# A change to a kernel

A Trainium2 kernel in raw Bass. Each change is traced through the code before it is run; then its result is given, and at the end why.

## The inputs

From the reference program:

~~~python
kernel_name = 'mk_lm_tower_d1_tok_ids256_r4_a6d926'
~~~

The reference program's inputs, by name, type and shape:

~~~text
x: int32 [8, 512]
mask_BSS_b0_1: bool [8, 512, 512]
fside_BSS_rel_dist: float32 [8, 512, 512]
L0_tok_atom_embed: float32 [100, 64]
L0_tok_neighbor_embed: float32 [100, 64]
L0_tok_w_rd: float32 [64]
L0_tok_w1: float32 [128, 64]
L0_tok_b1: float32 [64]
L0_tok_gamma: float32 [64]
L0_tok_beta: float32 [64]
L0_tok_w2: float32 [64, 64]
L0_tok_b2: float32 [64]
L0_attn_Wq_comp: float32 [64, 64]
L0_attn_Wkv_comp: float32 [64, 64]
L0_attn_Wqc: float32 [64, 48]
L0_attn_Wqr: float32 [64, 16]
L0_attn_Wkc: float32 [64, 48]
L0_attn_Wkr: float32 [64, 16]
L0_attn_Wv: float32 [64, 64]
L0_ffn_Wq_pk: float32 [64, 512]
L0_ffn_pk_keys: float32 [2, 64, 8, 32]
L0_ffn_Wq: float32 [64, 512]
L0_ffn_keys_table: float32 [32768, 64]
L0_ffn_values_table: float32 [32768, 64]
L0_ffn_Wo: float32 [512, 64]
~~~

## The kernel

This version passes the check below. Parts that the changes do not touch are left out, as marked.

~~~python
import concourse.bass as bass
from concourse import mybir
from contextlib import ExitStack
F32 = mybir.dt.float32
BF16 = mybir.dt.bfloat16
U32 = mybir.dt.uint32
U8 = mybir.dt.uint8
ALU = mybir.AluOpType
ACT = mybir.ActivationFunctionType
AX = mybir.AxisListType
P = 128
NB, T, D = 8, 512, 64
NT = T // P
H = 8
DH = 2
GH = H - DH
NK = 64
TOPK = 16
LANES = 2 * H
SLOTS = 4
EPS = 1e-5
LOW = -3.0e38
# ... lines 23 to 31 stand in the diff
        self.uses, self.at = {}, {}
        self.full_sem, self.free_sem, self.banks = full, free, banks
        for step, bank in plan:
            self.at[step] = (bank, self.uses.get(bank, 0))
            self.uses[bank] = self.uses.get(bank, 0) + 1
    def bank(self, step):
        return self.banks[self.at[step][0]]
    def full(self, step):
        return self.full_sem[self.at[step][0]]
    def free(self, step):
        return self.free_sem[self.at[step][0]]
    def wait_full(self, eng, b, step):
        bank, n = self.at[step]
        eng.wait_ge(self.full_sem[bank], b * self.uses[bank] + n + 1)
    def wait_free(self, eng, b, step):
        bank, n = self.at[step]
        eng.wait_ge(self.free_sem[bank], b * self.uses[bank] + n + 1)
    def wait_room(self, eng, b, step):
        bank, n = self.at[step]
        if n:
            eng.wait_ge(self.free_sem[bank], b * self.uses[bank] + n)
# ... lines 53 to 87 stand in the diff
def tower(nc, d, out):
    ctx = ExitStack()
    with ctx:
        def sb(name, shape, dt=F32):
            return ctx.enter_context(nc.sbuf_tensor(name, shape, dt))
        def sem(name):
            return ctx.enter_context(nc.semaphore(name))
# ... lines 95 to 102 left out
        rel = sb("rel", [P, NT, T])
        adj = sb("adj", [P, NT, T], U8)
        emb = sb("emb", [P, NT, 2 * D])
        wide = sb("wide", [P, NT, T])
# ... lines 107 to 111 left out
        hid = sb("hid", [P, NT, D])
        sq = sb("sq", [P, NT, D])
        gate = sb("gate", [P, NT, D])
        stat = sb("stat", [P, 4, NT])
        tok = sb("tok", [P, NT, D])
        lnT = sb("lnT", [D, T])
        actT = lnT[:, :]
        qT = sb("qT", [D, T])
        kT = sb("kT", [D, T])
        val = sb("val", [P, NT, D])
        sim = sb("sim", [P, NT, LANES * NK])
        prob = [sb(f"prob{i}", [P, T]) for i in range(2)]
        ropeA, ropeB = prob[0][0:D, :], prob[1][0:D, :]
# ... lines 125 to 131 stand in the diff
        cand = sb("cand", [P, H, NC])
        candi = sb("candi", [P, H, NC])
        fin = sb("fin", [P, H, TOPK])
# ... lines 135 to 137 left out
        fsum = sb("fsum", [P, 2, H])
        ident16 = sb("ident16", [P, P], BF16)
        spread = sb("spread", [P, NCHUNK, P], BF16)
# ... lines 141 to 163 stand in the diff
        names = ["T", "M", "S0", "S1", "O", "L", "D", "A"]
        banks = {n: ctx.enter_context(nc.psum_tensor(n, [P, 512], F32)) for n in names}
        front = Phase(FRONT, {n: sem("front_full_" + n) for n in names[:5]},
                      {n: sem("front_free_" + n) for n in names[:5]}, banks)
        back = Phase(BACK, {n: sem("back_full_" + n) for n in names[:5]},
# ... lines 169 to 176 stand in the diff
        blocks_in = [sem(f"blocks_in{i}") for i in range(RING)]
        block_used = sem("block_used")
        weights_in, rel_in, adj_in, ids_in = sem("weights_in"), sem("rel_in"), sem("adj_in"), sem("ids_in")
        emb_in = sem("emb_in")
# ... lines 181 to 185 left out
        qk_ready = sem("qk_ready")
        front_max, front_norm = sem("front_max"), sem("front_norm")
        back_max, back_norm = sem("back_max"), sem("back_norm")
        fin_ready, fin_exp = sem("fin_ready"), sem("fin_exp")
# ... lines 190 to 199 stand in the diff
        block = ctx.enter_context(nc.Block())
        order = ["ident", "noteye"] + [n for n in w if n not in ("ident", "noteye")]
# ... lines 202 to 208 left out
        def is_last(c):
# ... lines 210 to 226 stand in the diff
                one = bass.ds(b, 1)
                sp.dma_start(out[one, :, :].rearrange("b (t p) n -> p (b t) n", p=P), y[:, :, :]).then_inc(y_out, 16)
# ... lines 229 to 250 left out
        def _(pool):
            def gather_embeddings(b):
                pool.wait_ge(ids_in, b * 16 + 16)
                if not is_first(b):
                    front.wait_full(pool, b - 1, "nbr")
                    front.wait_full(pool, b - 1, "emb")
                hold(pool, pool_holds)
                for t in range(NT):
# ... lines 259 to 264 stand in the diff
                    pool.wait_ge(slot_free, c * TILES + g + 1)
                    hold(pool, pool_holds)
                    at = (h - DH) * TOPK
                    for s in range(TOPK):
                        pool.indirect_dma_start(rows[:, g % SLOTS, s, :], None, d["table"],
# ... lines 270 to 276 stand in the diff
        def _(pe):
            mm = nc.tensor.matmul
            def transposes(ph, b, step, parts, width):
                ph.wait_room(pe, b, step)
                if width < P:
                    hold(pe, pe_holds)
# ... lines 283 to 289 stand in the diff
                        ph.wait_free(pe, b, f"k{h}")
                    step = f"S{h},{i}"
                    ph.wait_room(pe, b, step)
# ... lines 293 to 307 left out
                for n, (h, i) in enumerate(order):
                    if i == 0 and h:
                        output(h - 1)
                    if n + 1 < len(order):
# ... lines 312 to 351 stand in the diff
                    hold(pe, pe_holds)
                    mm(front.bank(step)[0:D, :], w[lhs][lo:lo + D, :], compT[lo:lo + D, :], start=True, stop=True).then_inc(front.full(step), 1)
                front.wait_room(pe, b, "v")
                hold(pe, pe_holds)
# ... lines 356 to 375 stand in the diff
                    for s in range(2):
                        front.wait_room(pe, b, f"sim{t},{s}")
                        for g in range(2):
                            m = 2 * s + g
# ... lines 380 to 389 stand in the diff
                    back.wait_room(pe, c, f"{what}{h}")
                    if what == "q":
                        hold(pe, pe_holds)
                        mm(back.bank(f"q{h}")[0:D, :], w["wq"][:, h * D:(h + 1) * D], lnT_cur[:, :], start=True, stop=True).then_inc(back.full(f"q{h}"), 1)
                        return
                    if is_last(c) and h >= DH:
                        pe.wait_ge(slot_free, c * TILES + (h - DH + 1) * NT + SLOTS)
# ... lines 397 to 429 stand in the diff
                    v = n - 2
# ... lines 431 to 434 left out
                    if n < DH * NCHUNK:
                        dense.wait_room(pe, c, f"L{hd},{m}")
                        for i in range(3):
                            last = mm(dense.bank(f"L{hd},{m}")[:, :], spread[:, m, :], parts[i][:, hd, :], start=(i == 0), stop=(i == 2))
# ... lines 439 to 453 left out
                    if n < DH * NCHUNK:
                        dense.wait_room(pe, c, f"D{hd},{m}")
                        mm(dense.bank(f"D{hd},{m}")[:, :], spread[:, m, :], stairT[:, hd, :], start=True, stop=True).then_inc(dense.full(f"D{hd},{m}"), 1)
# ... lines 457 to 471 stand in the diff
        def _(act):
            fn = nc.scalar.activation
            def copy(ph, b, step, dst, src, scale=1.0):
                ph.wait_full(act, b, step)
                fn(dst, src, ACT.Copy, scale=scale).then_inc(ph.free(step), 1)
            def rstd(b, n):
                act.wait_ge(var_ready, b * 3 + n + 1)
# ... lines 479 to 485 stand in the diff
                    if n >= 2:
                        ph.wait_full(act, b, "P%d,%d" % order[n - 2])
                    act.wait_ge(norm_max, b * len(order) + n + 1)
                    m = (i + 1) * P
# ... lines 490 to 498 stand in the diff
                exps(0)
                yield
                for n, (h, i) in enumerate(order):
# ... lines 502 to 509 left out
                    copy(ph, b, step, probT[:, 0:i + 1, i * P:(i + 1) * P],
# ... lines 511 to 558 stand in the diff
                    v = n - 2
                    headed = v > 0 and v % NCHUNK == 0
                    done = v // NCHUNK - 1
                    if headed:
                        copy(dense, c, f"acc{done}", kvT[:, :], dense.bank(f"acc{done}")[:, :])
                    if n < DH * NCHUNK:
                        if n >= 3:
                            act.wait_ge(block_used, c * DH * NCHUNK + n - 2)
                        dense.wait_full(act, c, f"L{hd},{m}")
                        fn(dprob[n % 3][:, :], dense.bank(f"L{hd},{m}")[:, :], ACT.Exp).then_inc(dense.free(f"L{hd},{m}"), 1)
                    if headed:
                        dense.wait_full(act, c, f"kv{done}")
                        if not is_first(c):
                            act.wait_ge(kv_ready, c)
                        for t in range(NT):
                            last = fn(kv[:, t, done, :], dense.bank(f"kv{done}")[:, t * P:(t + 1) * P], ACT.Copy, scale=inv[:, t, done:done + 1])
                        last.then_inc(dense.free(f"kv{done}"), 1)
                    yield
            def keep_kv(c):
                act.wait_ge(slot_free, c * TILES + TILES + SLOTS)
                dense.wait_free(act, c, f"kv{DH - 1}")
                if not is_first(c):
                    back.wait_full(act, c - 1, "out")
# ... lines 582 to 607 stand in the diff
            V = nc.vector
            steps = [0]
            def mark(ins):
                steps[0] += 1
                ins.then_inc(vec, 1)
                return steps[0]
            def wait(n):
                dve.wait_ge(vec, n)
            def done(ins):
                wait(mark(ins))
# ... lines 618 to 628 left out
            def normalise(b, n, src, dst):
                done(V.tensor_reduce(stat[:, 0, :], src, AX.X, ALU.add))
                done(V.tensor_scalar(stat[:, 0, :], stat[:, 0, :], 1.0 / D, None, ALU.mult))
                done(V.tensor_tensor(dst, src, over(stat[:, 0, :], D), ALU.subtract))
# ... lines 633 to 638 stand in the diff
                def maxima(n):
                    h, i = order[n]
                    step = f"S{h},{i}"
                    S = ph.bank(step)
# ... lines 643 to 648 left out
                for n, (h, i) in enumerate(order):
# ... lines 650 to 653 left out
                    ph.wait_free(dve, b, f"S{h},{i}")
                    j = i % 2
# ... lines 656 to 661 stand in the diff
                for t in range(NT):
                    own = rel[:, t, t * P:(t + 1) * P]
                    n = mark(V.tensor_tensor(own, own, w["noteye"][:, :], ALU.mult))
                wait(n)
# ... lines 666 to 693 stand in the diff
                    V.tensor_tensor(ropeA[:, :], front.bank(a)[0:D, :], w[cos][:, :], ALU.mult).then_inc(front.free(a), 1)
                    front.wait_full(dve, b, s)
                    V.tensor_tensor(ropeB[:, :], front.bank(s)[0:D, :], w[sin][:, :], ALU.mult).then_inc(front.free(s), 1)
                    front.wait_free(dve, b, a)
                    front.wait_free(dve, b, s)
                    if dst is qT:
# ... lines 700 to 721 stand in the diff
                def index8(lanes, src, vals, inds, lo, m):
# ... lines 723 to 733 left out
                S, B, I = (lambda r: sim[:, t, r * NK:(r + 1) * NK]), (lambda r: best[:, r, :]), (lambda r: besti[:, r, :])
# ... lines 735 to 779 left out
                for hd in range(DH):
                    for a in range(TOPK):
                        mark(V.tensor_scalar(hots[hd][:, a, 0:NK], w["key_iota"][:, 0:NK], bestf[:, hd, a:a + 1], stair[:, hd, a:a + 1],
                                             ALU.is_equal, ALU.mult))
                        last = V.tensor_scalar(hots[hd][:, a, NK:P], w["key_iota"][:, NK:P], bestf[:, H + hd, a:a + 1], float(TOPK - a),
                                               ALU.is_equal, ALU.mult)
# ... lines 786 to 794 stand in the diff
                    done(V.tensor_tensor(lane, lane, candi[:, h:h + 2, :].unsqueeze(2).to_broadcast([P, 2, TOPK, NC]), ALU.mult))
                    done(V.tensor_reduce(bestf[:, h:h + 2, :].rearrange("p h s -> p (h s)"), hot[:, :, :], AX.X, ALU.add))
# ... lines 797 to 816 stand in the diff
                        hd, m = divmod(n - 1, NCHUNK)
                        at = dprob[(n - 1) % 3]
                        dense.wait_full(dve, c, f"D{hd},{m}")
                        dense.wait_free(dve, c, f"L{hd},{m}")
                        V.scalar_tensor_tensor(at[:, :], dense.bank(f"D{hd},{m}")[:, :], float(TOPK) + 0.5, at[:, :],
                                               ALU.is_gt, ALU.mult).then_inc(dense.free(f"D{hd},{m}"), 1)
                    yield 0
            def combine(c, g, between):
# ... lines 825 to 830 left out
                between()
# ... lines 832 to 851 stand in the diff
                    if need[0] is not None and g >= need[0]:
                        need[0] = next(others, None)
                for g in range(TILES):
                    def between():
                        for _ in range(pace(g)):
                            step(g)
                    combine(c, g, between)
                while need[0] is not None:
                    step(TILES)
                section_end()
            def run(*parts):
                for part in parts:
                    yield 0
# ... lines 865 to 881 stand in the diff
            mark(V.tensor_copy(ident16[:, :], w["ident"][:, :]))
            wide_spread = spread[:, :, :].rearrange("p m (j i) -> p (m j) i", i=NK)
            mark(V.tensor_copy(wide_spread[0:NK, :, :], w["ident"][0:NK, 0:NK].unsqueeze(1).to_broadcast([NK, NK, NK])))
            mark(V.tensor_copy(wide_spread[NK:P, :, :], over(w["ident"][NK:P, NK:P], NK)))
# ... lines 886 to 911 left out
    keys = np.zeros((4, P, 4, NK), f)
# ... lines 913 to 942 left out
~~~

## The check

Each version is built for the chip and then run in the instruction-level simulator with its race detector on. The run must end, and the outputs must be finite and agree with the reference within bounds. A version can fail by a data race, a semaphore race, a deadlock, NaN or inf, wrong values, a read of memory that it has not written, or a refusal by the build. The simulator fills memory that was never written with NaN and refuses most reads of bytes that still belong to an earlier tile. The race detector takes semaphore waits and drains, with what follows from them, as order. Queue order serves between TensorE's matmuls and transposes, except in the row-tile case below; on another engine it does not order a compute instruction's write after an earlier compute instruction's read, whatever the distance. It also counts as data races, when nothing orders them, two engines on one PSUM bank and 32-partition quadrant, reads included; two matmuls from different row tiles of one tiling mode into one bank and quadrant; and two Pool instructions in which different Q7 cores both read or both write the same 16 partitions, the cores being counted from each operand's start partition. A wait on an engine's compute instruction covers its earlier compute instructions. Most reads of SBUF or PSUM bytes last written under another tensor's name are refused, padding included.

## Change 1, to the kernel above

~~~diff
--- before.py
+++ after.py
@@ -23,9 +23,14 @@
 STAIR = [(0, 1, 16), (1, 1, 8), (2, 2, 5), (4, 4, 3), (8, 8, 1)]
 NCHUNK = NK * NK // P
 GROUP = 4
-RING = 4
+RING = 2
+HOTS_AT = 5
+TOP_STEPS = HOTS_AT + DH + GH // 2 + 1
+FRONT_DENSE = (1, 2)
+BACK_TOPS = (3, 2)
 PACE_LAST = 9
-PACE = [9, 9, 9, 6]
+PACE_FIRST = 7
+PACE = [9, 9, 9, 9]
 NC = sum(na * nb for _, na, nb in STAIR)
 class Phase:
     def __init__(self, plan, full, free, banks):
@@ -53,35 +58,37 @@
     def wait_all_free(self, eng, b):
         for bank, k in self.uses.items():
             eng.wait_ge(self.free_sem[bank], b * k + k)
-def attention_plan(heads, projected):
-    plan = []
-    for h in range(heads):
-        if projected:
-            plan += [(f"q{h}", "M"), (f"k{h}", "M")]
+def attention_plan():
+    plan = [("q0", "M"), ("k0", "M")]
+    for h in range(H):
         plan += [(f"S{h},{i}", f"S{i % 2}") for i in range(NT)]
         plan += [(f"P{h},{i}", "T") for i in range(NT)]
-        plan += [(f"o{h}", "O")]
+        if h + 1 < H:
+            plan += [(f"q{h + 1}", "M"), (f"k{h + 1}", "M")]
+        plan += [(f"o{h}", "M")]
     return plan
 FRONT = ([("rel0", "T"), ("rel1", "M"), ("rel2", "S0"), ("rel3", "S1"),
-          ("nbr", "O"), ("emb", "T"), ("h", "M"), ("silu", "T"), ("tok", "O"), ("ln1", "T"),
+          ("emb", "T"), ("nbr", "O"), ("h", "M"), ("silu", "T"), ("tok", "O"), ("ln1", "T"),
           ("comp", "M"), ("qA", "S0"), ("qB", "S1"), ("kA", "O"), ("kB", "M"), ("v", "T")]
-         + attention_plan(1, False) + [("att", "M"), ("ln2", "T")]
+         + [(f"S0,{i}", f"S{i % 2}") for i in range(NT)] + [(f"P0,{i}", "T") for i in range(NT)]
+         + [("o0", "O"), ("att", "M"), ("ln2", "T")]
          + [(f"qpk{m}", bank) for m, bank in enumerate(["M", "S0", "S1", "O"])]
          + [(f"sim{t},{s}", ["T", "M", "S0", "S1", "O"][(2 * t + s) % 5]) for t in range(NT) for s in range(2)])
-BACK = attention_plan(H, True) + [("out", "M")]
+BACK = attention_plan() + [("out", "O")]
 DENSE = [use for d in range(DH) for use in
          [(f"{x}{d},{m}", x) for m in range(NCHUNK) for x in ("L", "D")] + [(f"acc{d}", "A"), (f"kv{d}", "A")]]
-RANKS = [("stair0", "T"), ("log0", "M"), ("stair1", "S0"), ("log1", "S1")]
-def merge(a, b):
+RANKS = [("stair0", "L"), ("stair1", "D")] + [(f"log{t}", "A") for t in range(NT)]
+def merge(a, b, na=1, nb=1):
     ends = object()
-    turn, other = [a, next(a)], [b, next(b)]
-    while turn is not None:
-        yield turn[1]
-        turn[1] = next(turn[0], ends)
-        if turn[1] is ends:
-            turn, other = other, None
-        elif other is not None:
-            turn, other = other, turn
+    parts = [[a, next(a), na], [b, next(b), nb]]
+    while parts:
+        for part in list(parts):
+            for _ in range(part[2]):
+                yield part[1]
+                part[1] = next(part[0], ends)
+                if part[1] is ends:
+                    parts.remove(part)
+                    break
 def drain(steps):
     for _ in steps:
         pass
@@ -125,7 +132,7 @@
         negmax = sb("negmax", [P, 2])
         psum = sb("psum", [P, 2])
         pinv = sb("pinv", [P, 2])
-        oT = sim[0:D, :, :].rearrange("p t (a n) -> p (t a) n", n=T)
+        oT = sb("oT", [D, T])
         best = sb("best", [P, LANES, TOPK])
         besti = sb("besti", [P, LANES, TOPK], U32)
         bestf = sb("bestf", [P, LANES, TOPK])
@@ -141,23 +148,22 @@
         logs = sb("logs", [P, DH, 2, NK])
         picked = sb("picked", [P, DH, NC])
         stair = sb("stair", [P, DH, TOPK])
-        hots = [wide[:, 2 * d:2 * d + 2, :].rearrange("p a n -> p (a n)").bitcast(BF16).rearrange("p (a n) -> p a n", n=P)
+        hots = [rel[:, 2 * d:2 * d + 2, :].rearrange("p a n -> p (a n)").bitcast(BF16).rearrange("p (a n) -> p a n", n=P)
                 for d in range(DH)]
         stairT = sb("stairT", [P, DH, T], BF16)
         parts = [sb(f"part{i}", [P, DH, T], BF16) for i in range(3)]
-        rest = [prob[1], prob[0]]
         dprob = [sb(f"dprob{i}", [P, T]) for i in range(3)]
+        rest = dprob[0][:, 0:DH * P].rearrange("p (h n) -> p h n", h=DH)
         kvT = sb("kvT", [P, T])
         block_rows = sb("block_rows", [P, RING, GROUP, 2 * D])
         inv = sb("inv", [P, NT, DH])
-        new_inv = sb("new_inv", [P, NT, DH])
         idx = sb("idx", [P, NT, GH * TOPK], U32)
         wgt = sb("wgt", [P, NT, GH * TOPK])
         rows = sb("rows", [P, SLOTS, TOPK, 2 * D])
         kv = sb("kv", [P, NT, H, 2 * D])
         kv_cur = sb("kv_cur", [P, NT, H, 2 * D])
-        lnT_cur = sb("lnT_cur", [D, T])
-        tok_cur = sb("tok_cur", [P, NT, D])
+        lnT_mid, lnT_cur = sb("lnT_mid", [D, T]), sb("lnT_cur", [D, T])
+        tok_mid, tok_cur = sb("tok_mid", [P, NT, D]), sb("tok_cur", [P, NT, D])
         khT = [sb(f"khT{i}", [D, T]) for i in range(2)]
         qhT = [sb(f"qhT{i}", [D, T]) for i in range(2)]
         y = sb("y", [P, NT, D])
@@ -169,8 +175,8 @@
                      {n: sem("back_free_" + n) for n in names[:5]}, banks)
         dense = Phase(DENSE, {n: sem("dense_full_" + n) for n in names[5:]},
                       {n: sem("dense_free_" + n) for n in names[5:]}, banks)
-        ranks = Phase(RANKS, {n: sem("ranks_full_" + n) for n in names[:4]},
-                      {n: sem("ranks_free_" + n) for n in names[:4]}, banks)
+        ranks = Phase(RANKS, {n: sem("ranks_full_" + n) for n in names[5:]},
+                      {n: sem("ranks_free_" + n) for n in names[5:]}, banks)
         spread_ready = sem("spread_ready")
         hot_ready, hot_used = sem("hot_ready"), sem("hot_used")
         high_done, mid_done, parts_ready = sem("high_done"), sem("mid_done"), sem("parts_ready")
@@ -190,10 +196,11 @@
         idx_ready = sem("idx_ready")
         slot_free = sem("slot_free")
         rows_in = [sem(f"rows_in{i}") for i in range(SLOTS)]
-        cur_ready = sem("cur_ready")
+        mid_ready, cur_ready = sem("mid_ready"), sem("cur_ready")
+        tok_ready = sem("tok_ready")
         kv_ready = sem("kv_ready")
         y_out = sem("y_out")
-        pe_holds, pool_holds, dve_holds = sem("pe_holds"), sem("pool_holds"), sem("dve_holds")
+        pe_holds, pool_holds, dve_holds, sp_holds = sem("pe_holds"), sem("pool_holds"), sem("dve_holds"), sem("sp_holds")
         vec = sem("vec")
         NW = 16 * len(w)
         TILES = NT * GH
@@ -210,17 +217,25 @@
             return isinstance(c, int) and c == NB - 1
         def is_first(b):
             return isinstance(b, int) and b == 0
+        def logs_of(t):
+            return ranks.bank(f"log{t}")[:, 0:DH * P].rearrange("p (h n) -> p h n", h=DH)
+        def all_tiles(steps, b):
+            for t in range(NT):
+                yield from steps(b, t)
         def hold(eng, own):
             eng.sem_inc(own, 1)
         @block.sync
         def _(sp):
             def load(b):
+                one = bass.ds(b, 1)
                 if not is_first(b):
                     front.wait_full(sp, b - 1, "rel3")
                     sp.wait_ge(emb_in, (b - 1) * 64 + 64)
-                one = bass.ds(b, 1)
                 sp.dma_start(ids[:, :], d["x"][one, :, :].rearrange("b p t -> p (b t)")).then_inc(ids_in, 16)
                 sp.dma_start(adj[:, :, :], d["adj"][one, :, :].rearrange("b (t p) j -> p (b t) j", p=P)).then_inc(adj_in, 16)
+                if not is_first(b):
+                    sp.wait_ge(hot_used, b * NT * DH)
+                    hold(sp, sp_holds)
                 sp.dma_start(rel[:, :, :], d["rel"][one, :, :].rearrange("b (t p) j -> p (b t) j", p=P)).then_inc(rel_in, 16)
             def store(b):
                 back.wait_free(sp, b, "out")
@@ -259,6 +274,8 @@
                     pool.indirect_dma_start(emb[:, t, :], None, d["embed"], bass.IndirectOffsetOnAxis(ids[:, t:t + 1], 0)).then_inc(emb_in, 16)
             def gather_rows(c):
                 for g in range(TILES):
+                    if g == 1 and not is_last(c):
+                        gather_embeddings(c + 1)
                     t, h = place(c, g)
                     if h % 2 == 0:
                         pool.wait_ge(idx_ready, (c * NT + t) * (GH // 2) + (h - DH) // 2 + 1)
@@ -270,7 +287,6 @@
                                                 bass.IndirectOffsetOnAxis(idx[:, t, at + s:at + s + 1], 0)).then_inc(rows_in[g % SLOTS], 16)
             gather_embeddings(0)
             with pool.Fori(0, NB - 1) as c:
-                gather_embeddings(c + 1)
                 gather_rows(c)
             gather_rows(NB - 1)
         @block.tensor
@@ -283,7 +299,7 @@
                 for t, a in enumerate(parts):
                     last = nc.tensor.transpose(ph.bank(step)[0:width, t * P:(t + 1) * P], a, w["ident"][:, :])
                 last.then_inc(ph.full(step), 1)
-            def attend(ph, b, heads, fetch, queries, keys, values, norm):
+            def attend(ph, b, heads, fetch, queries, keys, values, norm, project=None):
                 order = [(h, i) for h in range(heads) for i in range(NT)]
                 def scores(h, i):
                     if i == 0 and fetch is not None:
@@ -312,40 +328,53 @@
                         scores(*order[n + 1])
                     if h + 1 < heads and i in (1, 2):
                         fetch(h + 1, "qk"[i - 1])
+                    if i == 1 and h and project is not None:
+                        project(h - 1)
                     yield
                     pe.wait_ge(norm, b * len(order) + n + 1)
                     transposes(ph, b, f"P{h},{i}", [prob[i % 2][:, k * P:(k + 1) * P] for k in range(i + 1)], P)
                     yield
                 output(heads - 1)
+                yield
             def run_front(b):
+                yield
                 pe.wait_ge(rel_masked, b + 1)
                 for j in range(NT):
                     transposes(front, b, f"rel{j}", [rel[:, t, j * P:(j + 1) * P] for t in range(NT)], P)
                 pe.wait_ge(emb_in, b * 64 + 64)
                 transposes(front, b, "emb", [emb[:, t, :] for t in range(NT)], P)
+                yield
                 for j in range(NT):
                     front.wait_free(pe, b, f"rel{j}")
                 for j in range(NT):
                     last = mm(front.bank("nbr")[:, :], emb[:, j, :], relT[:, j, :], start=(j == 0), stop=(j == NT - 1))
                 last.then_inc(front.full("nbr"), 1)
+                yield
                 front.wait_free(pe, b, "emb")
                 front.wait_free(pe, b, "nbr")
                 front.wait_room(pe, b, "h")
                 for t in range(NT):
                     last = mm(front.bank("h")[:, t * D:(t + 1) * D], xT[:, t * P:(t + 1) * P], w["w1"][:, :], start=True, stop=True)
                 last.then_inc(front.full("h"), 1)
+                for _ in range(5):
+                    yield
                 pe.wait_ge(silu_ready, b + 1)
                 transposes(front, b, "silu", [hid[:, t, :] for t in range(NT)], D)
+                yield
                 front.wait_free(pe, b, "silu")
                 front.wait_room(pe, b, "tok")
                 for t in range(NT):
                     last = mm(front.bank("tok")[:, t * D:(t + 1) * D], actT[:, t * P:(t + 1) * P], w["w2"][:, :], start=True, stop=True)
                 last.then_inc(front.full("tok"), 1)
+                yield
+                yield
                 pe.wait_ge(ln_ready, b * 2 + 1)
                 transposes(front, b, "ln1", [hid[:, t, :] for t in range(NT)], D)
+                yield
                 front.wait_free(pe, b, "ln1")
                 front.wait_room(pe, b, "comp")
                 mm(front.bank("comp")[:, :], w["wcomp"][:, :], lnT[:, :], start=True, stop=True).then_inc(front.full("comp"), 1)
+                yield
                 front.wait_free(pe, b, "comp")
                 for step, lhs, lo in (("qA", "wq_a", 0), ("qB", "wq_b", 0), ("kA", "wk_a", D), ("kB", "wk_b", D)):
                     front.wait_room(pe, b, step)
@@ -356,20 +385,26 @@
                 for t in range(NT):
                     last = mm(front.bank("v")[:, t * D:(t + 1) * D], compT[D:P, t * P:(t + 1) * P], w["wv"][D:P, :], start=True, stop=True)
                 last.then_inc(front.full("v"), 1)
+                yield
+                yield
                 pe.wait_ge(qk_ready, b + 1)
                 front.wait_free(pe, b, "v")
-                drain(attend(front, b, 1, None, lambda h: qT, lambda h: kT, lambda h, k: val[:, k, :], front_norm))
+                yield from attend(front, b, 1, None, lambda h: qT, lambda h: kT, lambda h, k: val[:, k, :], front_norm)
                 front.wait_free(pe, b, "o0")
                 front.wait_room(pe, b, "att")
                 for t in range(NT):
-                    last = mm(front.bank("att")[:, t * D:(t + 1) * D], oT[:, 0, t * P:(t + 1) * P], w["ident"][0:D, 0:D], start=True, stop=True)
+                    last = mm(front.bank("att")[:, t * D:(t + 1) * D], oT[:, t * P:(t + 1) * P], w["ident"][0:D, 0:D], start=True, stop=True)
                 last.then_inc(front.full("att"), 1)
+                yield
+                yield
                 pe.wait_ge(ln_ready, b * 2 + 2)
                 transposes(front, b, "ln2", [hid[:, t, :] for t in range(NT)], D)
+                yield
                 front.wait_free(pe, b, "ln2")
                 for m in range(4):
                     front.wait_room(pe, b, f"qpk{m}")
                     mm(front.bank(f"qpk{m}")[:, :], w["wpk"][:, m * P:(m + 1) * P], lnT[:, :], start=True, stop=True).then_inc(front.full(f"qpk{m}"), 1)
+                yield
                 for m in range(4):
                     front.wait_free(pe, b, f"qpk{m}")
                 for t in range(NT):
@@ -380,10 +415,13 @@
                             last = mm(front.bank(f"sim{t},{s}")[:, g * 256:(g + 1) * 256], qpkT[:, m, t * P:(t + 1) * P],
                                       w["keys"][:, m * 256:(m + 1) * 256], start=True, stop=True)
                         last.then_inc(front.full(f"sim{t},{s}"), 1)
+                    yield
                 front.wait_all_free(pe, b)
             def run_back(c):
                 src = kv if is_last(c) else kv_cur
                 pe.wait_ge(cur_ready, c + 1)
+                pe.wait_ge(tok_ready, c + 1)
+                mm(back.bank("out")[:, 0:NT * D], w["ident"][:, :], tok_cur[:, :, :].rearrange("p t n -> p (t n)"), start=True, stop=False)
                 if not is_last(c):
                     pe.wait_ge(kv_ready, c + 1)
                 def fetch(h, what):
@@ -397,33 +435,40 @@
                     elif is_last(c):
                         dense.wait_free(pe, c, f"kv{h}")
                     transposes(back, c, f"k{h}", [src[:, t, h, :] for t in range(NT)], P)
-                yield from attend(back, c, H, fetch, lambda h: qhT[h % 2], lambda h: khT[h % 2], lambda h, k: src[:, k, h, D:2 * D], back_norm)
-                back.wait_free(pe, c, f"o{H - 1}")
-                back.wait_room(pe, c, "out")
-                for t in range(NT):
-                    for h in range(H):
-                        last = mm(back.bank("out")[:, t * D:(t + 1) * D], oT[:, h, t * P:(t + 1) * P], w["wo"][:, h * D:(h + 1) * D],
-                                  start=(h == 0), stop=(h == H - 1))
-                last.then_inc(back.full("out"), 1)
+                def project(h):
+                    back.wait_free(pe, c, f"o{h}")
+                    for t in range(NT):
+                        last = mm(back.bank("out")[:, t * D:(t + 1) * D], oT[:, t * P:(t + 1) * P], w["wo"][:, h * D:(h + 1) * D],
+                                  start=False, stop=(h == H - 1))
+                    if h == H - 1:
+                        last.then_inc(back.full("out"), 1)
+                yield from attend(back, c, H, fetch, lambda h: qhT[h % 2], lambda h: khT[h % 2], lambda h, k: src[:, k, h, D:2 * D], back_norm, project)
+                project(H - 1)
                 back.wait_all_free(pe, c)
-            def run_ranks(b):
-                for t in range(NT):
-                    for hd in range(DH):
+            def run_ranks(b, t):
+                for k in range(TOP_STEPS):
+                    if HOTS_AT <= k - 1 < HOTS_AT + DH:
+                        hd = k - 1 - HOTS_AT
+                        if hd == 0:
+                            ranks.wait_room(pe, b, f"log{t}")
                         pe.wait_ge(hot_ready, b * NT * DH + t * DH + hd + 1)
-                        last = nc.tensor.transpose(ranks.bank(f"log{hd}")[:, t * P:(t + 1) * P],
+                        last = nc.tensor.transpose(ranks.bank(f"log{t}")[:, hd * P:(hd + 1) * P],
                                                    logs[:, hd, :, :].rearrange("p s k -> p (s k)"), w["ident"][:, :])
-                        if t == NT - 1:
-                            last.then_inc(ranks.full(f"log{hd}"), 1)
+                        if hd == DH - 1:
+                            last.then_inc(ranks.full(f"log{t}"), 1)
                         for a in range(TOPK):
                             last = mm(ranks.bank(f"stair{hd}")[:, t * P:(t + 1) * P], hots[hd][:, a, :], ident16[:, :],
                                       start=(a == 0), stop=(a == TOPK - 1))
                         last.then_inc(hot_used, 1)
-                pe.wait_ge(hot_used, b * NT * DH + NT * DH)
-                for hd in range(DH):
-                    pe.sem_inc(ranks.full(f"stair{hd}"), 1)
-                ranks.wait_all_free(pe, b)
+                    if t == NT - 1 and k == HOTS_AT + DH + 1:
+                        pe.wait_ge(hot_used, b * NT * DH + NT * DH)
+                        for hd in range(DH):
+                            pe.sem_inc(ranks.full(f"stair{hd}"), 1)
+                    if t == NT - 1 and k == TOP_STEPS - 1:
+                        ranks.wait_all_free(pe, b)
+                    yield
             def run_dense(c):
-                pe.wait_ge(parts_ready, c * DH + DH)
+                pe.wait_ge(parts_ready, c * NT + NT)
                 LOADS = NCHUNK // GROUP
                 for n in range(DH * NCHUNK + 3):
                     hd, m = divmod(n, NCHUNK)
@@ -457,15 +502,13 @@
                     yield
                 dense.wait_all_free(pe, c)
             pe.wait_ge(weights_in, NW)
-            run_front(0)
-            run_ranks(0)
-            drain(run_dense(0))
-            run_front(1)
-            run_ranks(1)
+            drain(run_front(0))
+            drain(all_tiles(run_ranks, 0))
+            drain(merge(run_front(1), run_dense(0), *FRONT_DENSE))
+            drain(all_tiles(run_ranks, 1))
             with pe.Fori(1, NB - 1) as c:
-                drain(merge(run_back(c - 1), run_dense(c)))
-                run_front(c + 1)
-                run_ranks(c + 1)
+                drain(merge(run_front(c + 1), run_dense(c), *FRONT_DENSE))
+                drain(merge(run_back(c - 1), all_tiles(run_ranks, c + 1), *BACK_TOPS))
             drain(merge(run_back(NB - 2), run_dense(NB - 1)))
             drain(run_back(NB - 1))
         @block.scalar
@@ -479,7 +522,7 @@
                 fn(stat[:, 2, :], stat[:, 1, :], ACT.Ln).then_inc(log_done, 1)
                 act.wait_ge(log_done, b * 3 + n + 1)
                 fn(stat[:, 3, :], stat[:, 2, :], ACT.Exp, scale=-0.5).then_inc(rstd_ready, 1)
-            def attend(ph, b, heads, fetch, norm_max, scored):
+            def attend(ph, b, heads, fetch, norm_max):
                 order = [(h, i) for h in range(heads) for i in range(NT)]
                 def exps(n):
                     h, i = order[n]
@@ -490,9 +533,7 @@
                     fn(prob[i % 2][:, 0:m], ph.bank(f"S{h},{i}")[:, 0:m], ACT.Exp, bias=negmax[:, i % 2:i % 2 + 1],
                        accum_out=psum[:, i % 2:i % 2 + 1]).then_inc(ph.free(f"S{h},{i}"), 1)
                 def output(h):
-                    if h == 0 and scored is not None:
-                        act.wait_ge(idx_ready, scored)
-                    copy(ph, b, f"o{h}", oT[:, h, :], ph.bank(f"o{h}")[0:D, :])
+                    copy(ph, b, f"o{h}", oT[:, :], ph.bank(f"o{h}")[0:D, :])
                 if fetch is not None:
                     fetch(0, "q")
                     fetch(0, "k")
@@ -511,48 +552,79 @@
                          ph.bank(step)[:, 0:(i + 1) * P].rearrange("p (k q) -> p k q", q=P))
                     yield
                 output(heads - 1)
+                yield
             def run_front(b):
+                yield
                 for j in range(NT):
                     copy(front, b, f"rel{j}", relT[:, j, :], front.bank(f"rel{j}")[:, :])
                 copy(front, b, "emb", xT[0:D, :], front.bank("emb")[0:D, :])
+                yield
                 copy(front, b, "nbr", xT[D:P, :], front.bank("nbr")[D:P, :], scale=w["wrd"][D:P, 0:1])
+                yield
+                yield
                 rstd(b, 0)
+                yield
                 act.wait_ge(gate_in, b + 1)
                 fn(gate[:, :, :], hid[:, :, :], ACT.Exp, scale=-1.0).then_inc(gate_exp, 1)
+                yield
+                yield
+                yield
                 copy(front, b, "silu", actT[:, :], front.bank("silu")[0:D, :])
+                yield
+                yield
                 rstd(b, 1)
+                yield
                 copy(front, b, "ln1", lnT[:, :], front.bank("ln1")[0:D, :])
+                yield
                 copy(front, b, "comp", compT[:, :], front.bank("comp")[:, :])
+                yield
                 copy(front, b, "v", val[:, :, :], front.bank("v")[:, 0:NT * D].rearrange("p (t n) -> p t n", n=D))
-                drain(attend(front, b, 1, None, front_max, None if is_first(b) else b * NT * (GH // 2)))
+                yield
+                yield
+                yield from attend(front, b, 1, None, front_max)
+                yield
                 rstd(b, 2)
+                yield
                 copy(front, b, "ln2", lnT[:, :], front.bank("ln2")[0:D, :])
+                yield
                 for m in range(4):
                     copy(front, b, f"qpk{m}", qpkT[:, m, :], front.bank(f"qpk{m}")[:, :])
+                yield
                 for t in range(NT):
                     for s in range(2):
                         copy(front, b, f"sim{t},{s}", sim[:, t, s * 512:(s + 1) * 512], front.bank(f"sim{t},{s}")[:, :])
-            def fin_exps(b, t):
-                act.wait_ge(fin_ready, b * NT + t + 1)
-                fn(fin[:, :, :], fin[:, :, :], ACT.Exp).then_inc(fin_exp, 1)
+                    yield
+            def run_ranks(b, t):
+                for k in range(TOP_STEPS):
+                    if k == HOTS_AT + 1:
+                        act.wait_ge(fin_ready, b * NT + t + 1)
+                        fn(fin[:, :, :], fin[:, :, :], ACT.Exp).then_inc(fin_exp, 1)
+                    here = slice(t * P, (t + 1) * P)
+                    if k == HOTS_AT + DH + 1:
+                        ranks.wait_full(act, b, f"log{t}")
+                        fn(parts[0][:, :, here], logs_of(t), ACT.Copy).then_inc(high_done, 1)
+                    if k == HOTS_AT + DH + 2:
+                        ranks.wait_free(act, b, f"log{t}")
+                        fn(parts[1][:, :, here], rest[:, :, :], ACT.Copy).then_inc(mid_done, 1)
+                        if t == NT - 1:
+                            for hd in range(DH):
+                                copy(ranks, b, f"stair{hd}", stairT[:, hd, :], ranks.bank(f"stair{hd}")[:, :])
+                    yield
             def keep(c):
+                if not is_first(c):
+                    act.wait_ge(mid_ready, c)
+                    fn(lnT_cur[:, :], lnT_mid[:, :], ACT.Copy).then_inc(cur_ready, 1)
+                    act.wait_ge(cur_ready, c)
                 front.wait_free(act, c, "ln2")
-                fn(lnT_cur[:, :], lnT[:, :], ACT.Copy).then_inc(cur_ready, 1)
+                fn(lnT_mid[:, :], lnT[:, :], ACT.Copy).then_inc(mid_ready, 1)
+                act.wait_ge(mid_ready, c + 1)
             def run_back(c):
                 def fetch(h, what):
                     if what == "q":
                         copy(back, c, f"q{h}", qhT[h % 2][:, :], back.bank(f"q{h}")[0:D, :], scale=D ** -0.5)
                     else:
                         copy(back, c, f"k{h}", khT[h % 2][:, :], back.bank(f"k{h}")[0:D, :])
-                yield from attend(back, c, H, fetch, back_max, (c + 1) * NT * (GH // 2))
-            def run_ranks(b):
-                for hd in range(DH):
-                    copy(ranks, b, f"stair{hd}", stairT[:, hd, :], ranks.bank(f"stair{hd}")[:, :])
-                    ranks.wait_full(act, b, f"log{hd}")
-                    fn(parts[0][:, hd, :], ranks.bank(f"log{hd}")[:, :], ACT.Copy).then_inc(high_done, 1)
-                for hd in range(DH):
-                    ranks.wait_free(act, b, f"log{hd}")
-                    fn(parts[1][:, hd, :], rest[hd][:, :], ACT.Copy).then_inc(mid_done, 1)
+                yield from attend(back, c, H, fetch, back_max)
             def run_dense(c):
                 for n in range(DH * NCHUNK + 3):
                     hd, m = divmod(n, NCHUNK)
@@ -582,26 +654,21 @@
                 fn(kv_cur[:, :, :, :], kv[:, :, :, :], ACT.Copy).then_inc(kv_ready, 1)
             load_weights(act, order[1::2])
             act.wait_ge(weights_in, NW)
-            def prepare_next(c):
-                keep(c)
-                act.wait_ge(cur_ready, c + 1)
-                run_front(c + 1)
-                for t in range(NT):
-                    fin_exps(c + 1, t)
-                run_ranks(c + 1)
-            run_front(0)
-            for t in range(NT):
-                fin_exps(0, t)
-            run_ranks(0)
-            drain(run_dense(0))
-            prepare_next(0)
+            drain(run_front(0))
+            drain(all_tiles(run_ranks, 0))
+            keep(0)
+            drain(merge(run_front(1), run_dense(0), *FRONT_DENSE))
+            drain(all_tiles(run_ranks, 1))
             with act.Fori(1, NB - 1) as c:
                 keep_kv(c - 1)
-                drain(merge(run_back(c - 1), run_dense(c)))
-                prepare_next(c)
+                keep(c)
+                drain(merge(run_front(c + 1), run_dense(c), *FRONT_DENSE))
+                drain(merge(run_back(c - 1), all_tiles(run_ranks, c + 1), *BACK_TOPS))
             keep_kv(NB - 2)
+            keep(NB - 1)
             drain(merge(run_back(NB - 2), run_dense(NB - 1)))
-            keep(NB - 1)
+            act.wait_ge(mid_ready, NB)
+            fn(lnT_cur[:, :], lnT_mid[:, :], ACT.Copy).then_inc(cur_ready, 1)
             drain(run_back(NB - 1))
         @block.vector
         def _(dve):
@@ -633,6 +700,7 @@
                 done(V.tensor_tensor(sq[:, :, :], dst, dst, ALU.mult))
                 done(V.tensor_reduce(stat[:, 1, :], sq[:, :, :], AX.X, ALU.add))
                 V.tensor_scalar(stat[:, 1, :], stat[:, 1, :], 1.0 / D, EPS, ALU.mult, ALU.add).then_inc(var_ready, 1)
+                yield 0
                 dve.wait_ge(rstd_ready, b * 3 + n + 1)
             def attend(ph, b, heads, norm_max, norm, sums=lambda h: 0):
                 order = [(h, i) for h in range(heads) for i in range(NT)]
@@ -656,6 +724,7 @@
                     done(V.reciprocal(pinv[:, j:j + 1], psum[:, j:j + 1]))
                     m = (i + 1) * P
                     V.tensor_scalar(prob[j][:, 0:m], prob[j][:, 0:m], pinv[:, j:j + 1], None, ALU.mult).then_inc(norm, 1)
+                yield 0
             def run_front(b):
                 dve.wait_ge(rel_in, b * 16 + 16)
                 dve.wait_ge(adj_in, b * 16 + 16)
@@ -666,28 +735,33 @@
                 for t in range(NT):
                     last = V.tensor_tensor(rel[:, t, :], rel[:, t, :], adj[:, t, :], ALU.mult)
                 last.then_inc(rel_masked, 1)
-                yield 0
+                for _ in range(3):
+                    yield 0
                 front.wait_full(dve, b, "h")
                 if not is_first(b):
                     front.wait_full(dve, b - 1, "ln2")
                 V.tensor_tensor(gate[:, :, :], grid("h"), tiles(w["b1"][:, :]), ALU.add).then_inc(front.free("h"), 1)
                 front.wait_free(dve, b, "h")
-                normalise(b, 0, gate[:, :, :], hid[:, :, :])
+                yield from normalise(b, 0, gate[:, :, :], hid[:, :, :])
                 done(V.tensor_tensor(hid[:, :, :], hid[:, :, :], over(stat[:, 3, :], D), ALU.mult))
                 done(V.tensor_tensor(hid[:, :, :], hid[:, :, :], tiles(w["gamma"][:, :]), ALU.mult))
                 V.tensor_tensor(hid[:, :, :], hid[:, :, :], tiles(w["beta"][:, :]), ALU.add).then_inc(gate_in, 1)
+                yield 0
                 yield 0
                 dve.wait_ge(gate_exp, b + 1)
                 done(V.tensor_scalar(gate[:, :, :], gate[:, :, :], 1.0, None, ALU.add))
                 done(V.reciprocal(gate[:, :, :], gate[:, :, :]))
                 V.tensor_tensor(hid[:, :, :], hid[:, :, :], gate[:, :, :], ALU.mult).then_inc(silu_ready, 1)
                 yield 0
+                yield 0
                 front.wait_full(dve, b, "tok")
                 V.tensor_tensor(tok[:, :, :], grid("tok"), tiles(w["b2"][:, :]), ALU.add).then_inc(front.free("tok"), 1)
                 front.wait_free(dve, b, "tok")
                 front.wait_full(dve, b, "silu")
-                normalise(b, 1, tok[:, :, :], hid[:, :, :])
+                yield from normalise(b, 1, tok[:, :, :], hid[:, :, :])
                 V.tensor_tensor(hid[:, :, :], hid[:, :, :], over(stat[:, 3, :], D), ALU.mult).then_inc(ln_ready, 1)
+                yield 0
+                yield 0
                 yield 0
                 for dst, a, s, cos, sin in ((qT, "qA", "qB", "cosq", "sinq"), (kT, "kA", "kB", "cosk", "sink")):
                     front.wait_full(dve, b, a)
@@ -700,22 +774,23 @@
                         done(V.tensor_tensor(dst[:, :], ropeA[:, :], ropeB[:, :], ALU.add))
                     else:
                         V.tensor_tensor(dst[:, :], ropeA[:, :], ropeB[:, :], ALU.add).then_inc(qk_ready, 1)
+                yield 0
+                yield 0
                 yield from attend(front, b, 1, front_max, front_norm)
                 yield 0
                 front.wait_full(dve, b, "att")
                 V.tensor_tensor(tok[:, :, :], grid("att"), tok[:, :, :], ALU.add).then_inc(front.free("att"), 1)
                 front.wait_free(dve, b, "att")
                 front.wait_full(dve, b, "ln1")
-                yield 0
-                normalise(b, 2, tok[:, :, :], hid[:, :, :])
+                yield from normalise(b, 2, tok[:, :, :], hid[:, :, :])
                 V.tensor_tensor(hid[:, :, :], hid[:, :, :], over(stat[:, 3, :], D), ALU.mult).then_inc(ln_ready, 1)
-            def top(b, t):
+                for _ in range(6):
+                    yield 0
+            def top(b, t, need=0):
                 front.wait_free(dve, b, f"sim{t},0")
                 front.wait_free(dve, b, f"sim{t},1")
-                if t:
+                if t or not is_first(b):
                     dve.wait_ge(hot_used, b * NT * DH + t * DH)
-                else:
-                    front.wait_full(dve, b, f"sim{NT - 1},1")
                 done(V.tensor_copy(fsum[:, 0, :], sim[:, t, 0:H]))
                 def first8(lanes, src, vals):
                     return [mark(V.max(vals(r)[:, 0:8], src(r))) for r in lanes]
@@ -786,9 +861,12 @@
                         if a < TOPK - 1:
                             mark(last)
                     last.then_inc(hot_ready, 1)
-                    yield 0
+                    yield need if hd == DH - 1 else 0
+                here = slice(t * P, (t + 1) * P)
                 for h in range(DH, H, 2):
-                    yield 0
+                    if h == DH + 2:
+                        dve.wait_ge(high_done, b * NT + t + 1)
+                        V.tensor_tensor(rest[:, :, :], logs_of(t), parts[0][:, :, here], ALU.subtract).then_inc(ranks.free(f"log{t}"), 1)
                     lane = hot[:, :, :].rearrange("p (h s) n -> p h s n", h=2)
                     done(V.tensor_tensor(hot[:, :, :], over(finf[:, h:h + 2, :].rearrange("p h s -> p (h s)"), NC),
                                          w["iota"][:, :].unsqueeze(1).to_broadcast([P, 2 * TOPK, NC]), ALU.is_equal))
@@ -797,20 +875,16 @@
                     at = (h - DH) * TOPK
                     V.tensor_tensor(idx[:, t, at:at + 2 * TOPK], bestf[:, h:h + 2, :].rearrange("p h s -> p (h s)"),
                                     w["head_base"][:, h * TOPK:(h + 2) * TOPK], ALU.add).then_inc(idx_ready, 1)
+                    yield 0
                 dve.wait_ge(fin_exp, b * NT + t + 1)
                 done(V.tensor_reduce(fsum[:, 0, :], fin[:, :, :], AX.X, ALU.add))
                 done(V.reciprocal(fsum[:, 1, :], fsum[:, 0, :]))
-                mark(V.tensor_copy(new_inv[:, t, :], fsum[:, 1, 0:DH]))
+                mark(V.tensor_copy(inv[:, t, :], fsum[:, 1, 0:DH]))
                 done(V.tensor_tensor(wgt[:, t, :].rearrange("p (h s) -> p h s", h=GH), fin[:, DH:H, :], over(fsum[:, 1, DH:H], TOPK), ALU.mult))
-            def run_ranks(b):
-                for hd in range(DH):
-                    dve.wait_ge(high_done, b * DH + hd + 1)
-                    V.tensor_tensor(rest[hd][:, :], ranks.bank(f"log{hd}")[:, :], parts[0][:, hd, :], ALU.subtract).then_inc(ranks.free(f"log{hd}"), 1)
-                done(V.tensor_copy(inv[:, :, :], new_inv[:, :, :]))
-                for hd in range(DH):
-                    yield 0
-                    dve.wait_ge(mid_done, b * DH + hd + 1)
-                    V.tensor_tensor(parts[2][:, hd, :], rest[hd][:, :], parts[1][:, hd, :], ALU.subtract).then_inc(parts_ready, 1)
+                dve.wait_ge(mid_done, b * NT + t + 1)
+                V.tensor_tensor(parts[2][:, :, here], rest[:, :, :], parts[1][:, :, here], ALU.subtract).then_inc(parts_ready, 1)
+                dve.wait_ge(parts_ready, b * NT + t + 1)
+                yield 0
             def run_dense(c):
                 for n in range(DH * NCHUNK + 3):
                     if 1 <= n <= DH * NCHUNK:
@@ -832,20 +906,18 @@
                 wait(n)
                 V.tensor_reduce(kv[:, t, h, :], slot.rearrange("p s n -> p n s"), AX.X, ALU.add).then_inc(slot_free, 1)
             def keep(c):
-                done(V.tensor_copy(tok_cur[:, :, :], tok[:, :, :]))
+                if not is_first(c):
+                    V.tensor_copy(tok_cur[:, :, :], tok_mid[:, :, :]).then_inc(tok_ready, 1)
+                    dve.wait_ge(tok_ready, c)
+                done(V.tensor_copy(tok_mid[:, :, :], tok[:, :, :]))
             def run_back(c):
                 if is_last(c):
                     yield from attend(back, c, H, back_max, back_norm, lambda h: max(0, (h - DH + 1) * NT))
                 else:
                     yield from attend(back, c, H, back_max, back_norm)
-                yield 0
                 back.wait_full(dve, c, "out")
                 dve.wait_ge(y_out, c * 16 + 16)
-                V.tensor_tensor(y[:, :, :], back.bank("out")[:, 0:NT * D].rearrange("p (t n) -> p t n", n=D), tok_cur[:, :, :], ALU.add).then_inc(back.free("out"), 1)
-                back.wait_free(dve, c, "out")
-            def prepare_next(c):
-                keep(c)
-                yield from run_front(c + 1)
+                V.tensor_copy(y[:, :, :], back.bank("out")[:, 0:NT * D].rearrange("p (t n) -> p t n", n=D)).then_inc(back.free("out"), 1)
             def weave(c, others, pace):
                 need = [next(others)]
                 def step(g):
@@ -865,17 +937,21 @@
                     yield from part
             def next_tops(c):
                 for t in range(NT):
-                    yield (t + 1) * GH
-                    yield from top(c + 1, t)
+                    yield from top(c + 1, t, (t + 1) * GH)
             def body(c):
                 if is_first(c):
-                    weave(c, run(top(0, 1), top(0, 2), top(0, 3), run_ranks(0), run_dense(0), prepare_next(c), next_tops(c), run_ranks(c + 1)), lambda g: PACE[g // GH])
+                    weave(c, run(top(0, 1), top(0, 2), top(0, 3), kept(c), merge(run_front(c + 1), run_dense(c), *FRONT_DENSE),
+                                 next_tops(c)), lambda g: PACE_FIRST)
                 elif is_last(c):
-                    weave(c, run(merge(run_back(c - 1), run_dense(c)), last_back(c)), lambda g: PACE_LAST)
+                    weave(c, run(kept(c), merge(run_back(c - 1), run_dense(c)), last_back(c)), lambda g: PACE_LAST)
                 else:
-                    weave(c, run(merge(run_back(c - 1), run_dense(c)), prepare_next(c), next_tops(c), run_ranks(c + 1)), lambda g: PACE[g // GH])
+                    weave(c, run(kept(c), merge(run_front(c + 1), run_dense(c), *FRONT_DENSE),
+                                 merge(run_back(c - 1), next_tops(c), *BACK_TOPS)), lambda g: PACE[g // GH])
+            def kept(c):
+                keep(c)
+                yield 0
             def last_back(c):
-                keep(c)
+                V.tensor_copy(tok_cur[:, :, :], tok_mid[:, :, :]).then_inc(tok_ready, 1)
                 yield from run_back(c)
             V.memset(y[:, :, :], 0.0).then_inc(slot_free, SLOTS)
             dve.wait_ge(weights_in, NW)
~~~

### Trace

1. Hunks in order.
- Constants: RING 4→2, HOTS_AT=5, TOP_STEPS=5+2+3+1=11, FRONT_DENSE=(1,2), BACK_TOPS=(3,2), new paces.
- Plans: back `o{h}` moves to bank M and `out` to O; ranks move to L, D, A; `merge` takes weights.
- Buffers: `oT` is its own [D,T]; `hots` move from `wide` to `rel`; `rest` becomes `dprob[0]`; `new_inv` goes; `lnT_mid` and `tok_mid` are added.
- Semaphores: `mid_ready`, `tok_ready`, `sp_holds` are new.
- Sync: the `rel` load waits on `hot_used`. Pool: embeddings are gathered at g==1.
- TensorE: `run_front` and `run_ranks` become generators; `out` accumulates per head from an identity product of `tok_cur`.
- ScalarE: front, ranks and keep are split into steps.
- VectorE: front, top and keep are split likewise; body merges front(c+1) with dense(c), then back(c-1) with the tops of c+1.

2. `hots` in `rel`: can the load of batch b overwrite them early? `sp.wait_ge(hot_used, b * NT * DH)` asks 8 for b=1, and TensorE increments `hot_used` twice per tile, so all four tiles of batch 0 have been read. In the other direction VectorE writes `hots` only after `front.wait_free(dve, b, f"sim{t},0")`, which lies behind the `rel` transposes on TensorE. Both directions are ordered.

3. SP order: front(c+1) now precedes back(c-1), so would a store(c-1) ahead of load(c+1) block? The SP loop is left out. In the passing code Pool gathered embeddings(c+1) before any row of c, so combine(c,0) already needed load(c+1) with back(c-1) unfinished. That rules out such an SP order.

4. `out` accumulation in bank O. The identity product uses `start=True, stop=False` over columns 0:256, and each later product `start=False`. The PSUM page of the Trainium skill says `first_mm` clears a bank's bits and later writes add where the bits are set. No other back step uses O. The switch from K=128 to K=64 is covered by `back.wait_free(pe, c, f"o{h}")`, since ScalarE's copy of o0 waited on a later TensorE instruction. As far as the bits go, the sum is sound.

5. Single `oT`: ScalarE writes o{h} after full(o{h}), and TensorE issues project(h-1) at i==1 of head h, before output(h). The wait covers the older read. M's plan q{h+1}, k{h+1}, o{h} matches fetch at i=1,2 and output at the next i=0.

6. `tok_mid` and `lnT_mid`. At c=1 `tok_cur` takes batch 0, `tok_ready` is 1, and TensorE's run_back(0) asks 1. At c=7 it reaches 7, and last_back makes 8. `cur_ready` goes the same way. Old readers are behind full(`out`), or full(q7) on the last round.

7. Ranks steps. VectorE writes `hots` for hd 0 and 1 in segments 5 and 6 (the first five yields are in lines left out; TOP_STEPS assumes them). TensorE reads at k=6,7, ScalarE does high at k=8, VectorE waits `high_done` in segment 8, ScalarE does mid at k=9, VectorE waits in segment 10. This runs forward.

8. Front merged with dense: are the segments aligned? All three engines use `merge(run_front, run_dense, 1, 2)`. The constructor runs F0 and D0. Each round then runs one F and two D, so the order is F0 D0 F1 D1 D2 F2 D3 D4 … F8 D15 D16 F9 D17.

Segments of TensorE's `run_front`: F1 rel and emb, F2 nbr, F3 h. `for _ in range(5): yield` makes the next work F8: silu. One `yield`, then F9: tok. Two yields, then F11: ln1; F12 comp; F13 qA to v.

ScalarE: F1 rel, F2 nbr, F4 rstd 0, F5 gate exp, F8 silu, F10 rstd 1, F11 ln1.

VectorE: F0 masks, `for _ in range(3)` gives F3 for h. The yield in `normalise` gives F4 up to `gate_in`. Two yields give F6 up to `silu_ready`. Two more give F8, which opens with `front.wait_full(dve, b, "tok")`.

So VectorE waits in F8 for what TensorE issues only in F9.

9. Does that difference of one segment matter, or does TensorE get to F9 alone? Between its F8 and F9 TensorE runs D15 and D16. In D15 (n=15, hd=0, m=15) stands `dense.wait_room(pe, c, f"D{hd},{m}")`. The D bank holds uses D0,0, D0,1 and so on, so D0,15 has index 15 and for c=0 the wait is free(D) >= 15.

VectorE increments free(D) in segment n for D{n-1}: `hd, m = divmod(n - 1, NCHUNK)` … `.then_inc(dense.free(f"D{hd},{m}"), 1)`. Through D14 it has made 14 increments (D0,0 to D0,13). The fifteenth comes in its D15, which is issued after its F8.

10. Is the tok wait really unmet? In batch 1, bank O has six front uses: nbr, tok, kA, o0, qpk3 and one sim. tok is index 1, so the wait is 1*6+2 = 8. Batch 0 gives 6 and nbr of batch 1 gives 7. Only TensorE's F9 gives 8.

The cycle is therefore: VectorE F8 waits for TensorE F9; TensorE F9 is behind its D15; TensorE D15 waits for VectorE D15; VectorE D15 is behind its F8. Each is a single instruction stream, so nothing passes the wait.

11. Could an earlier alignment spare it, or some left-out line hide a yield? VectorE's `run_front` and `normalise` are wholly printed up to this point, and so is TensorE's front. The lines left out of TensorE's `run_dense` do not hold the D `wait_room`, which is printed under `if n < DH * NCHUNK`, so it covers index n. Earlier pairs hold: F3 waits for h from TensorE F3, where both have run D0 to D4; F4 waits for ScalarE F4, behind D6 on each. F6 waits for gate exp in ScalarE F5. F8 is the first to look one segment ahead.

12. Does the first weave get there? Batch 0's front is drained alone on TensorE and ScalarE, and top(0,1) to top(0,3) close by step 7. At PACE_FIRST=7 VectorE then enters the merge of front(1) with dense(0). Combine calls do not free the D bank, so they cannot break the cycle.

13. Remaining places: `rest` in `dprob[0]` is guarded by `parts_ready` before dense and by log full after it; `inv` is rewritten only after `fin_exp`, behind dense on ScalarE. The idx overwrite is held by `yield need`, which `merge` yields directly before advancing that part. VectorE's rope in F12 again looks to TensorE's F13, but the stall in F8 comes first.

14. Weighing: no race or illegal operand was found ahead of the stall. The cycle of steps 8 to 10 is set by program order and holds on every schedule, in the first merged section with c=0. Forecast: the run stops with VectorE waiting for `tok` of batch 1 and TensorE for room in bank D.

Verdict before the run: it deadlocks (chance of passing: 8 in 100).

### Result

The version deadlocked.

~~~text
DeadlockException: Deadlock detected!
simulate(): machine quiescent with 21 timeline(s) still parked — deadlock:
  Core 0: PE waits for DVE, DVE waits for PE.
  The program has branches, so an instruction said to be still to come may never run.
  Core 0: PE is stuck at I-3317 (Matmult, kernel.py:501): dense_free_D (Sem124) is 14 and must be >= 15. DVE I-10757 (TensorScalarPtr, kernel.py:895) would add 1, but comes 9 instructions after I-10741, where DVE is stuck; 177 more instructions would add to it.
  Core 0: DVE is stuck at I-10741 (TensorTensor, 
~~~

## Why change 1 failed

Another version passed the same check. Against the failing version:

~~~diff
--- before.py
+++ after.py
@@ -356,7 +356,7 @@
                 for t in range(NT):
                     last = mm(front.bank("h")[:, t * D:(t + 1) * D], xT[:, t * P:(t + 1) * P], w["w1"][:, :], start=True, stop=True)
                 last.then_inc(front.full("h"), 1)
-                for _ in range(5):
+                for _ in range(4):
                     yield
                 pe.wait_ge(silu_ready, b + 1)
                 transposes(front, b, "silu", [hid[:, t, :] for t in range(NT)], D)
@@ -439,7 +439,7 @@
                     back.wait_free(pe, c, f"o{h}")
                     for t in range(NT):
                         last = mm(back.bank("out")[:, t * D:(t + 1) * D], oT[:, t * P:(t + 1) * P], w["wo"][:, h * D:(h + 1) * D],
-                                  start=False, stop=(h == H - 1))
+                                  start=False, stop=(h == H - 1 and t == NT - 1))
                     if h == H - 1:
                         last.then_inc(back.full("out"), 1)
                 yield from attend(back, c, H, fetch, lambda h: qhT[h % 2], lambda h: khT[h % 2], lambda h, k: src[:, k, h, D:2 * D], back_norm, project)
@@ -566,7 +566,6 @@
                 yield
                 act.wait_ge(gate_in, b + 1)
                 fn(gate[:, :, :], hid[:, :, :], ACT.Exp, scale=-1.0).then_inc(gate_exp, 1)
-                yield
                 yield
                 yield
                 copy(front, b, "silu", actT[:, :], front.bank("silu")[0:D, :])
@@ -915,6 +914,7 @@
                     yield from attend(back, c, H, back_max, back_norm, lambda h: max(0, (h - DH + 1) * NT))
                 else:
                     yield from attend(back, c, H, back_max, back_norm)
+                yield 0
                 back.wait_full(dve, c, "out")
                 dve.wait_ge(y_out, c * 16 + 16)
                 V.tensor_copy(y[:, :, :], back.bank("out")[:, 0:NT * D].rearrange("p (t n) -> p t n", n=D)).then_inc(back.free("out"), 1)
~~~

VectorE and TensorE each run `merge(run_front(...), run_dense(...), *FRONT_DENSE)` with weights (1, 2), so front segment k is followed by dense steps 2k-1 and 2k. VectorE reaches `front.wait_full(dve, b, "tok")` in front segment 8. On TensorE `for _ in range(5): yield` puts the `silu` transposes in segment 8 and the `tok` products in segment 9, behind dense step 15.

That step waits for room for D0,15. With c = 0 this is `dense_free_D` >= 15. VectorE has run dense steps 1 to 14 only, giving 14; the fifteenth increment is in its dense step 15, behind the `tok` wait. The message shows this: 14 against 15, with the next increment 9 instructions after I-10741. The message is cut after "TensorTensor", so the `tok` add is likely that instruction.

`range(4)` moves `tok` to segment 8, which cures this cycle. Dropping one ScalarE `yield` moves its second `rstd` from segment 10 to 9, where VectorE waits for it.

The deciding rule comes from the code: each stream stops at an unmet wait. A chip would likely hang too (not run): the page on TensorE pulls only LDWEIGHTS ahead and keeps matmuls in program order.

The trace in hindsight. The forecast was right. Steps 8 to 10 decided it, and the message confirms their 14 and 15 and the trip c = 0. The list of later mismatches in step 13 is short by at least one: VectorE waits for the second `rstd` in segment 9, and ScalarE issues it in segment 10. The rope mismatch it does name, VectorE 12 against TensorE 13, is gone in the passing version, where both are in 12. Steps 3, 7 and 12 lean on left-out lines: the SP loop, the early yields of `top`, and parts of `combine`. The deadlock came before most of the later sections, so it settles nothing about them; only the other version's pass speaks for them, and only where the diff leaves them as they were.

To carry over. When engine programs become generators merged at fixed weights, number the yields on each engine, and check that no engine waits in a segment for work another engine issues in a later one, behind a step that needs the first engine.
